# A change to a kernel

A Trainium2 kernel in Tile for eight cores. Each change is traced through the code before it is run; then its result is given, and at the end why.

## The inputs

From the reference program:

~~~python
kernel_name = 'mk_hybrid_d1_jaxref_r8_eeeca3'
~~~

The reference program's inputs, by name, type and shape, before any split over the cores:

~~~text
L0_attn_a_x: bfloat16 [4, 1024, 128]
L0_attn_a_wq: bfloat16 [128, 128]
L0_attn_a_aq: bfloat16 [16, 128]
L0_attn_a_bq: bfloat16 [128, 16]
L0_attn_a_wk: bfloat16 [128, 128]
L0_attn_a_ak: bfloat16 [16, 128]
L0_attn_a_bk: bfloat16 [128, 16]
L0_attn_a_wv: bfloat16 [128, 128]
L0_attn_a_av: bfloat16 [16, 128]
L0_attn_a_bv: bfloat16 [128, 16]
L0_attn_a_wo: bfloat16 [128, 128]
L0_attn_a_ao: bfloat16 [16, 128]
L0_attn_a_bo: bfloat16 [128, 16]
L0_attn_b_Wq: bfloat16 [128, 128]
L0_attn_b_bq: bfloat16 [128]
L0_attn_b_Wkd: bfloat16 [128, 64]
L0_attn_b_bkd: bfloat16 [64]
L0_attn_b_Wku: bfloat16 [32, 256]
L0_attn_b_bku: bfloat16 [256]
L0_attn_b_Wo: bfloat16 [128, 128]
L0_attn_b_bo: bfloat16 [128]
L0_ffn_router_w: bfloat16 [8, 128]
L0_ffn_w1: bfloat16 [8, 512, 128]
L0_ffn_w2: bfloat16 [8, 128, 512]
~~~

## The kernel

This version passes the check below. Lines that stand in the diff are not repeated here, as marked.

~~~python
import math
import ml_dtypes
import numpy as np
import concourse.bass as bass
from concourse import mybir
BF = mybir.dt.bfloat16
F32 = mybir.dt.float32
# ... lines 8 to 20 stand in the diff
    groups = [list(range(8))]
    bf = ml_dtypes.bfloat16
    eye = np.eye(128, dtype=bf)
    hm = np.zeros((128, 16), np.float32)
    for p in range(128):
        hm[p, p // 8] = 1.0
    kk = np.arange(128)[:, None]
    qq = np.arange(64)[None, :]
    dm = np.stack([(kk <= qq + 64 * p) for p in range(2)]).astype(bf)
# ... lines 30 to 390 stand in the diff
                    start=True, stop=True,
                )
# ... lines 393 to 420 stand in the diff
~~~

## The check

Each version is built for the chip and then run in the instruction-level simulator with its race detector on. The run must end, and the outputs must be finite and agree with the reference within bounds. A version can fail by a data race, a semaphore race, a deadlock, NaN or inf, wrong values, a read of memory that it has not written, or a refusal by the build. The simulator fills memory that was never written with NaN and refuses most reads of bytes that still belong to an earlier tile. Tile gives a tile its slot at its first write; tiles of one tag take their slots in the order in which the code first writes them, while other ready work may be reordered; a deadlock over slots is found when the kernel is built.

## Change 1, to the kernel above

~~~diff
--- before.py
+++ after.py
@@ -8,13 +8,29 @@
 U32 = mybir.dt.uint32
 ACT = mybir.ActivationFunctionType
 ALU = mybir.AluOpType
-AX = mybir.AxisListType
+ET = mybir.EngineType
 D = 128
 H = 16
 EPS = 1e-5
 SCALE = 1.0 / math.sqrt(8.0)
+KB = 1024
 def input_shard_spec():
     return {"L0_attn_a_x": (("core_a", "core_b"), None, None)}
+class Side:
+    def __init__(self):
+        self.q = []
+    def add(self, gen):
+        self.q.append(gen)
+    def step(self, n=1):
+        while n > 0 and self.q:
+            try:
+                next(self.q[0])
+                n -= 1
+            except StopIteration:
+                self.q.pop(0)
+    def drain(self):
+        while self.q:
+            self.step(1)
 def kernel(tc, ins, outs):
     nc = tc.nc
     out = outs[0]
@@ -30,361 +46,504 @@
     eye_d = nc.inline_tensor(eye, name="eye_c")
     hm_d = nc.inline_tensor(hm, name="hm_c")
     dm_d = nc.inline_tensor(dm, name="dm_c")
-    pid = nc.partition_id()
-    par = pid % 2
-    pair = pid - par
     with (
         tc.sbuf_pool(name="cst", bufs=1) as cst,
         tc.sbuf_pool(name="wk", bufs=2) as wk,
         tc.sbuf_pool(name="pp", bufs=1) as pp,
-        tc.psum_pool(name="psb", bufs=2) as psb,
-        tc.psum_pool(name="psa", bufs=2) as psa,
-        tc.psum_pool(name="psm", bufs=2) as psm,
+        tc.psum_pool(name="ps", bufs=1) as ps,
     ):
-        nc.scalar.preload_act_table_set("natural_log_exp_and_others")
+        cnt = {"big": 0, "hp": 0, "y": 0}
+        def big():
+            i = cnt["big"] % 3
+            cnt["big"] += 1
+            return ps.tile([128, 1024], F32, name=f"big{i}", offset=i * 4 * KB)
+        def hpt():
+            i = cnt["hp"] % 5
+            cnt["hp"] += 1
+            return ps.tile([128, 512], F32, name=f"hp{i}", offset=i * 2 * KB)
+        def yt():
+            i = cnt["y"] % 2
+            cnt["y"] += 1
+            return ps.tile([128, 2, 128], F32, name=f"y{i}", offset=(5 + i) * 2 * KB)
+        def acct():
+            return ps.tile([128, 2, H, 9], F32, name="acc", offset=12 * KB)
+        def misc(shape, dt):
+            return ps.tile(shape, dt, name="misc", offset=14 * KB)
+        def pro(i, shape, dt):
+            return ps.tile(shape, dt, name=f"pro{i}", offset=i * 2 * KB)
+        xin = ins["L0_attn_a_x"]
         xk = cst.tile([128, 8, D], BF, name="xk")
-        xin = ins["L0_attn_a_x"]
         xv = xin[0].rearrange("(k p) d -> p k d", p=128)
-        nc.sync.dma_start(out=xk[:, 0:4, :], in_=xv[:, 0:4, :])
-        nc.scalar.dma_start(out=xk[:, 4:8, :], in_=xv[:, 4:8, :])
         ident = cst.tile([128, 128], BF, name="ident")
-        nc.sync.dma_start(out=ident[:], in_=eye_d[:, :])
-        names = ["q", "k", "v", "o"]
         a4 = cst.tile([128, 128], BF, name="a4")
         b4 = cst.tile([128, 4, 32], BF, name="b4")
+        w4 = cst.tile([128, 4, 128], BF, name="w4")
+        hmt = cst.tile([128, 16], F32, name="hmt")
+        dmt = cst.tile([128, 64], BF, name="dmt")
+        xo = cst.tile([128, 4, D], BF, name="xo")
+        names = ["q", "k", "v", "o"]
         nc.vector.memset(b4[:], 0.0)
-        w4 = cst.tile([128, 4, 128], BF, name="w4")
-        for i, n in enumerate(names):
-            nc.sync.dma_start(out=w4[:, i, :], in_=ins[f"L0_attn_a_w{n}"][:, :])
-            nc.scalar.dma_start(out=a4[32 * i : 32 * i + 16, :], in_=ins[f"L0_attn_a_a{n}"][:, :])
-            nc.gpsimd.dma_start(out=b4[:, i, 0:16], in_=ins[f"L0_attn_a_b{n}"][:, :])
-        hmt = cst.tile([128, 16], F32, name="hmt")
-        nc.sync.dma_start(out=hmt[:], in_=hm_d[:, :])
-        dmt = cst.tile([128, 64], BF, name="dmt")
-        nc.sync.dma_start(out=dmt[:], in_=dm_d[bass.ds(par, 1), :, :].rearrange("a p f -> p (a f)"))
-        xo = cst.tile([128, 4, D], BF, name="xo")
+        def ld(eng, dst, src):
+            eng.dma_start(out=dst, in_=src)
+        def ldw(eng, i):
+            ld(eng, w4[:, i, :], ins[f"L0_attn_a_w{names[i]}"][:, :])
+        def lda(eng, i):
+            ld(eng, a4[32 * i : 32 * i + 16, :], ins[f"L0_attn_a_a{names[i]}"][:, :])
+        def ldb(eng, i):
+            ld(eng, b4[:, i, 0:16], ins[f"L0_attn_a_b{names[i]}"][:, :])
+        SP, AC, PL = nc.sync, nc.scalar, nc.gpsimd
+        ld(SP, xk[:, 0:4, :], xv[:, 0:4, :])
+        ld(AC, ident[:], eye_d[:, :])
+        ldw(SP, 0)
+        lda(AC, 0)
+        ldb(PL, 0)
+        ldw(SP, 1)
+        lda(AC, 1)
+        ldb(PL, 1)
+        ld(AC, xk[:, 4:8, :], xv[:, 4:8, :])
+        nc.scalar.preload_act_table_set("natural_log_exp_and_others")
+        ldb(PL, 2)
+        ldb(PL, 3)
+        ldw(SP, 2)
+        lda(SP, 2)
+        ld(SP, hmt[:], hm_d[:, :])
+        par = nc.sync.partition_id() % 2
+        ld(SP, dmt[:], dm_d[bass.ds(par, 1), :, :].rearrange("a p f -> p (a f)"))
+        ldw(SP, 3)
+        lda(SP, 3)
         xov = xin[0].rearrange("(t b a s) d -> b a s t d", b=2, a=2, s=64)
         for blk in range(2):
-            nc.sync.dma_start(
-                out=xo[64 * blk : 64 * blk + 64, :, :],
-                in_=xov[blk, bass.ds(par, 1)].rearrange("a s t d -> (a s) t d"),
+            ld(
+                SP, xo[64 * blk : 64 * blk + 64, :, :],
+                xov[blk, bass.ds(par, 1)].rearrange("a s t d -> (a s) t d"),
             )
         rw = cst.tile([8, 128], BF, name="rw")
-        nc.sync.dma_start(out=rw[:], in_=ins["L0_ffn_router_w"][:, :])
+        ld(SP, rw[:], ins["L0_ffn_router_w"][:, :])
+        w1t = cst.tile([128, 1, 4096], BF, name="w1t")
+        w2t = cst.tile([128, 4, 1024], BF, name="w2t")
+        nc.sync.dma_start_transpose(out=w1t[:], in_=ins["L0_ffn_w1"][:, :, :].rearrange("e f d -> (e f) d"))
+        nc.sync.dma_start_transpose(out=w2t[:], in_=ins["L0_ffn_w2"][:, :, :].rearrange("e d f -> (e d) f"))
         wqb = cst.tile([128, 128], BF, name="wqb")
-        nc.scalar.dma_start(out=wqb[:], in_=ins["L0_attn_b_Wq"][:, :])
+        ld(SP, wqb[:], ins["L0_attn_b_Wq"][:, :])
         wkd = cst.tile([128, 64], BF, name="wkd")
-        nc.scalar.dma_start(out=wkd[:], in_=ins["L0_attn_b_Wkd"][:, :])
+        ld(SP, wkd[:], ins["L0_attn_b_Wkd"][:, :])
         wku = cst.tile([65, 256], BF, name="wku")
-        nc.gpsimd.dma_start(out=wku[0:32, :], in_=ins["L0_attn_b_Wku"][:, :])
-        nc.gpsimd.dma_start(out=wku[32:64, :], in_=ins["L0_attn_b_Wku"][:, :])
-        nc.gpsimd.dma_start(out=wku[64:65, :], in_=ins["L0_attn_b_bku"][None, :])
+        ld(SP, wku[0:32, :], ins["L0_attn_b_Wku"][:, :])
+        ld(SP, wku[32:64, :], ins["L0_attn_b_Wku"][:, :])
+        ld(SP, wku[64:65, :], ins["L0_attn_b_bku"][None, :])
         wob = cst.tile([128, 128], BF, name="wob")
-        nc.scalar.dma_start(out=wob[:], in_=ins["L0_attn_b_Wo"][:, :])
+        ld(SP, wob[:], ins["L0_attn_b_Wo"][:, :])
         bqb = cst.tile([128, 1], BF, name="bqb")
-        nc.gpsimd.dma_start(out=bqb[:], in_=ins["L0_attn_b_bq"][:, None])
+        ld(SP, bqb[:], ins["L0_attn_b_bq"][:, None])
         bkb = cst.tile([128, 1], BF, name="bkb")
-        nc.gpsimd.dma_start(out=bkb[:], in_=ins["L0_attn_b_bku"][0:128][:, None])
+        ld(SP, bkb[:], ins["L0_attn_b_bku"][0:128][:, None])
         bkd = cst.tile([64, 1], BF, name="bkd")
-        nc.gpsimd.dma_start(out=bkd[:], in_=ins["L0_attn_b_bkd"][:, None])
+        ld(SP, bkd[:], ins["L0_attn_b_bkd"][:, None])
         bob = cst.tile([1, 128], BF, name="bob")
-        nc.gpsimd.dma_start(out=bob[:], in_=ins["L0_attn_b_bo"][None, :])
-        w1t = cst.tile([128, 1, 4096], BF, name="w1t")
-        nc.sync.dma_start_transpose(out=w1t[:], in_=ins["L0_ffn_w1"][:, :, :].rearrange("e f d -> (e f) d"))
-        w2t = cst.tile([128, 4, 1024], BF, name="w2t")
-        nc.sync.dma_start_transpose(out=w2t[:], in_=ins["L0_ffn_w2"][:, :, :].rearrange("e d f -> (e d) f"))
+        ld(SP, bob[:], ins["L0_attn_b_bo"][None, :])
         ones1 = cst.tile([1, 128], BF, name="ones1")
-        nc.vector.memset(ones1[:], 1.0)
         mhalf = cst.tile([128, 8], F32, name="mhalf")
-        nc.gpsimd.memset(mhalf[:], -0.5)
         econ = cst.tile([128, 2], F32, name="econ")
-        nc.gpsimd.memset(econ[:], math.e)
         iot = cst.tile([128, 8], F32, name="iot")
-        for e in range(8):
-            nc.gpsimd.memset(iot[:, e : e + 1], float(e))
         bkdf = cst.tile([64, 1], F32, name="bkdf")
-        nc.gpsimd.tensor_copy(bkdf[:], bkd[:])
-        p0 = [pp.tile([128, 4, 256], BF, name=f"p0_{i}") for i in range(3)]
-        p1 = [pp.tile([128, 4, 256], BF, name=f"p1_{i}") for i in range(2)]
+        epst = cst.tile([128, 1], F32, name="epst")
+        p0 = [pp.tile([128, 4, 256], BF, name=f"p0_{i}") for i in range(4)]
+        p1 = [pp.tile([128, 4, 256], BF, name=f"p1_{i}") for i in range(3)]
         p2 = [pp.tile([128, 8, 128], BF, name=f"p2_{i}") for i in range(2)]
-        p3 = pp.tile([128, 16, 128], BF, name="p3")
+        p3 = [pp.tile([128, 16, 128], BF, name=f"p3_{i}") for i in range(1)]
+        va = [cst.tile([128, 8, H, 9], BF, name=f"va{i}") for i in range(2)]
+        qm = cst.tile([128, H, 512], BF, name="qm")
+        kt = [cst.tile([128, 8, 128], BF, name=f"kt{i}") for i in range(2)]
+        xr = [cst.tile([128, 2, D], F32, name=f"xr{i}") for i in range(2)]
+        gla = [cst.tile([64, 8, 256], BF, name=f"gla{i}") for i in range(2)]
+        gl = [cst.tile([65, 4, 2, 64], BF, name=f"gl{i}") for i in range(2)]
+        bT = cst.tile([128, 128], BF, name="bT")
+        weff = cst.tile([128, 4, 128], BF, name="weff")
+        rT = cst.tile([128, 8], BF, name="rT")
+        xnT = cst.tile([128, 1024], BF, name="xnT")
+        qt = cst.tile([128, 512], BF, name="qt")
+        sched = tc.manual_schedule(engines={ET.PE, ET.Activation, ET.DVE, ET.Pool})
+        sched.__enter__()
+        nc.vector.memset(epst[:], EPS)
         for t in p1:
             nc.gpsimd.memset(t[:, :, 0:64], 0.0)
-        nc.gpsimd.memset(p3[:, :, 0:64], 0.0)
-        va = [cst.tile([128, 8, H, 9], BF, name=f"va{i}") for i in range(2)]
-        for t in va:
-            nc.gpsimd.memset(t[:, :, :, 8:9], 1.0)
-        def ln_stats(xt, n, tag):
-            st = wk.tile([128, n, 6], F32, name=f"st{tag}")
-            mv = wk.tile([128, n, 2], F32, name=f"mv{tag}")
-            rs = wk.tile([128, n], F32, name=f"rs{tag}")
-            for t in range(n):
-                nc.vector.bn_stats(st[:, t, :], xt[:, t, :])
-                nc.vector.bn_aggr(mv[:, t, :], st[:, t, :])
-            nc.vector.tensor_scalar(rs[:], mv[:, :, 1], EPS, None, op0=ALU.add)
-            nc.gpsimd.tensor_tensor(rs[:], rs[:], mhalf[:, 0:n], op=ALU.pow)
-            return mv, rs
-        def ln_T(xt, n, dst, tag):
-            mv, rs = ln_stats(xt, n, tag)
-            xn = wk.tile([128, n, D], BF, name=f"xn{tag}")
-            tp = psm.tile([128, n, 128], BF, name="misc")
-            for t in range(n):
+        nc.gpsimd.memset(va[0][:, :, :, 8:9], 1.0)
+        def init_late():
+            for t in p3:
+                nc.gpsimd.memset(t[:, :, 0:64], 0.0)
+            nc.gpsimd.memset(mhalf[:], -0.5)
+            nc.gpsimd.memset(econ[:], math.e)
+            for e in range(8):
+                nc.gpsimd.memset(iot[:, e : e + 1], float(e))
+            nc.gpsimd.memset(va[1][:, :, :, 8:9], 1.0)
+            for g in gl:
+                nc.gpsimd.memset(g[64:65], 1.0)
+            nc.gpsimd.memset(ones1[:], 1.0)
+            nc.gpsimd.tensor_copy(bkdf[:], bkd[:])
+        def ln_group(g):
+            st = wk.tile([128, 4, 6], F32, name="sta")
+            mv = wk.tile([128, 4, 2], F32, name="mva")
+            rs = wk.tile([128, 4], F32, name="rsa")
+            xn = wk.tile([128, 4, D], BF, name="xna")
+            x4 = xk[:, 4 * g : 4 * g + 4, :]
+            for t in range(4):
+                nc.vector.bn_stats(st[:, t, :], x4[:, t, :])
+                if t:
+                    nc.vector.bn_aggr(mv[:, t - 1, :], st[:, t - 1, :])
+            nc.vector.bn_aggr(mv[:, 3, :], st[:, 3, :])
+            yield
+            nc.scalar.activation(rs[:], mv[:, :, 1], ACT.Ln, bias=epst[:])
+            nc.scalar.activation(rs[:], rs[:], ACT.Exp, scale=-0.5)
+            yield
+            tp = pro(4 + g, [128, 4, 128], BF) if g == 0 else misc([128, 4, 128], BF)
+            for t in range(4):
                 nc.vector.tensor_scalar(
-                    xn[:, t, :], xt[:, t, :], mv[:, t, 0:1], rs[:, t : t + 1],
-                    op0=ALU.subtract, op1=ALU.mult,
+                    xn[:, t, :], x4[:, t, :], mv[:, t, 0:1], rs[:, t : t + 1], op0=ALU.subtract, op1=ALU.mult
                 )
                 nc.tensor.transpose(tp[:, t, :], xn[:, t, :], ident[:])
-            nc.vector.tensor_copy(dst, tp[:].rearrange("p n f -> p (n f)"))
-        bps = psm.tile([128, 128], F32, name="misc")
+                if g:
+                    yield
+            nc.vector.tensor_copy(xnT[:, 512 * g : 512 * g + 512], tp[:].rearrange("p n f -> p (n f)"))
+            yield
+        def weights_a(lst, pt):
+            for j, i in enumerate(lst):
+                nc.tensor.matmul(pt[:, j, :], lhsT=w4[:, i, :], rhs=ident[:], start=True, stop=False)
+                nc.tensor.matmul(
+                    pt[:, j, :], lhsT=a4[32 * i : 32 * i + 16, :], rhs=bT[32 * i : 32 * i + 16, :],
+                    start=False, stop=True,
+                )
+        par_pe = nc.tensor.partition_id() % 2
+        def q_proj(g, pt):
+            nc.tensor.matmul(
+                pt, lhsT=weff[:, 0, :],
+                rhs=xnT[:, 512 * g : 512 * g + 512].rearrange("p (k a s) -> p k a s", a=2, s=64)[
+                    :, :, bass.ds(par_pe, 1), :
+                ].rearrange("p k a s -> p k (a s)"),
+                start=True, stop=True,
+            )
+        def mask_q(src, h0, h1, half):
+            for h in range(h0, h1):
+                nc.vector.tensor_scalar(
+                    qm[:, h, 256 * half : 256 * half + 256], src, hmt[:, h : h + 1], None, op0=ALU.mult
+                )
+        def v_proj(g, k, pt):
+            nc.tensor.matmul(
+                pt, lhsT=xnT[:, 128 * (4 * g + k) : 128 * (4 * g + k) + 128], rhs=weff[:, 2, :], start=True, stop=True
+            )
+        lg0 = ln_group(0)
+        next(lg0)
+        bps = pro(0, [128, 128], F32)
         nc.tensor.matmul(bps[:], lhsT=b4[:].rearrange("p a b -> p (a b)"), rhs=ident[:], start=True, stop=True)
-        bT = cst.tile([128, 128], BF, name="bT")
         nc.scalar.mul(bT[:], bps[:], 1.0 / 16.0)
-        weff = cst.tile([128, 4, 128], BF, name="weff")
-        for i in range(4):
-            wps = psm.tile([128, 128], F32, name="misc")
-            nc.tensor.matmul(wps[:], lhsT=w4[:, i, :], rhs=ident[:], start=True, stop=False)
-            nc.tensor.matmul(
-                wps[:], lhsT=a4[32 * i : 32 * i + 16, :], rhs=bT[32 * i : 32 * i + 16, :],
-                start=False, stop=True,
-            )
-            nc.scalar.copy(weff[:, i, :], wps[:])
-        rps = psm.tile([128, 8], F32, name="misc")
-        nc.tensor.matmul(rps[:], lhsT=rw[:], rhs=ident[0:8, 0:8], start=True, stop=True)
-        rT = cst.tile([128, 8], BF, name="rT")
-        nc.scalar.copy(rT[:], rps[:])
-        qm = [cst.tile([128, H, 512], BF, name=f"qm{i}") for i in range(1)]
-        kt = [cst.tile([128, 8, 128], BF, name=f"kt{i}") for i in range(2)]
-        def mask_q(qmt, qt, lo, hi):
-            for h in range(H):
-                nc.vector.tensor_scalar(
-                    qmt[:, h, lo:hi], qt, hmt[:, h : h + 1], None, op0=ALU.mult
-                )
-        def attn_half(half, qmt, ktt, vat, finish):
-            q0 = half * 256
-            acc = psa.tile([128, 2, H, 9], F32, name="acc")
-            units = []
+        next(lg0)
+        wps = pro(1, [128, 2, 128], F32)
+        weights_a([0, 1], wps)
+        nc.scalar.copy(weff[:, 0:2, :], wps[:])
+        wps2 = pro(2, [128, 1, 128], F32)
+        weights_a([2], wps2)
+        next(lg0)
+        qp = pro(0, [128, 256], F32)
+        q_proj(0, qp[:])
+        kp = pro(3, [128, 512], F32)
+        nc.tensor.matmul(kp[:], lhsT=weff[:, 1, :], rhs=xnT[:, 0:512], start=True, stop=True)
+        nc.scalar.copy(kt[0][:, 0:4, :].rearrange("p k s -> p (k s)"), kp[:])
+        nc.vector.tensor_copy(qt[:, 0:256], qp[:])
+        nc.scalar.copy(weff[:, 2:3, :], wps2[:])
+        vp = pro(1, [128, 4, 128], F32)
+        for k in range(4):
+            v_proj(0, k, vp[:, k, :])
+        mask_q(qt[:, 0:256], 0, 4, 0)
+        nc.scalar.copy(va[0][:, 0:4, :, 0:8], vp[:].rearrange("p k (h d) -> p k h d", h=H))
+        def startup2():
+            for h in range(4, 16, 2):
+                mask_q(qt[:, 0:256], h, h + 2, 0)
+                yield
+            init_late()
+            yield from ln_group(1)
+            kp = misc([128, 512], F32)
+            nc.tensor.matmul(kp[:], lhsT=weff[:, 1, :], rhs=xnT[:, 512:1024], start=True, stop=True)
+            yield
+            nc.vector.tensor_copy(kt[0][:, 4:8, :].rearrange("p k s -> p (k s)"), kp[:])
+            yield
+            qp = misc([128, 256], F32)
+            q_proj(1, qp[:])
+            yield
+            nc.vector.tensor_copy(qt[:, 256:512], qp[:])
+            yield
+            for h in range(0, 8, 2):
+                mask_q(qt[:, 256:512], h, h + 2, 1)
+                yield
+            vp = misc([128, 4, 128], F32)
+            for k in range(4):
+                v_proj(1, k, vp[:, k, :])
+            yield
+            nc.vector.tensor_copy(va[0][:, 4:8, :, 0:8], vp[:].rearrange("p k (h d) -> p k h d", h=H))
+            yield
+            for h in range(8, 16, 2):
+                mask_q(qt[:, 256:512], h, h + 2, 1)
+                yield
+            wps = misc([128, 1, 128], F32)
+            weights_a([3], wps)
+            yield
+            nc.vector.tensor_copy(weff[:, 3:4, :], wps[:])
+            yield
+            rps = misc([128, 8], F32)
+            nc.tensor.matmul(rps[:], lhsT=rw[:], rhs=ident[0:8, 0:8], start=True, stop=True)
+            yield
+            nc.vector.tensor_copy(rT[:], rps[:])
+            yield
+        pc = [0, 0, 0, 0]
+        def units_of(half):
+            u = []
             for kb in range(4 * half):
                 for g in range(4):
-                    units.append((kb, None, range(4 * g, 4 * g + 4)))
+                    u.append((half, kb, None, range(4 * g, 4 * g + 4)))
             for r in range(4):
                 nh = (4, 4, 8, 16)[r]
                 for g in range(16 // nh):
-                    units.append((4 * half + r, r, range(nh * g, nh * g + nh)))
-            cnt = [0, 0, 0]
-            pend = []
-            first = [True]
-            def av(u):
-                kb, r, heads, pt = u
+                    u.append((half, 4 * half + r, r, range(nh * g, nh * g + nh)))
+            return u
+        def attention(ktt, vat, side, rate, after):
+            units = units_of(0) + units_of(1)
+            n_u = len(units)
+            sps, pts, accs = {}, {}, {}
+            def views(u, sp):
+                half, kb, r, heads = u
+                nh = len(heads)
+                if r == 1:
+                    v = sp[:].rearrange("p (b f) -> p b f", b=2)[:, :, 0:384].rearrange("p b (j n) -> p b j n", j=2)
+                    return v, (lambda j: v[:, j // 2, j % 2, :])
+                v = sp[:].rearrange("p (j n) -> p j n", j=nh)
+                return v, (lambda j: v[:, j, :])
+            def scores(i):
+                half, kb, r, heads = units[i]
+                n = 256 if r is None else 256 - 64 * r
+                sp = sps[i] = big()
+                _, sv = views(units[i], sp)
+                hi = 256 * half + 256
                 for j, h in enumerate(heads):
-                    if r in (None, 0, 1):
+                    nc.tensor.matmul(sv(j), lhsT=ktt[:, kb, :], rhs=qm[:, h, hi - n : hi], start=True, stop=True)
+            def softexp(i):
+                half, kb, r, heads = units[i]
+                nh = len(heads)
+                sp = sps.pop(i)
+                v, _ = views(units[i], sp)
+                ty = r or 0
+                pool = (p0, p1, p2, p3)[ty]
+                pt = pts[i] = pool[pc[ty] % len(pool)]
+                pc[ty] += 1
+                if ty == 1:
+                    o = pt[:, :, 64:256].rearrange("p (b j) n -> p b j n", b=2)
+                    dg = pt[:, :, 64:128]
+                elif ty == 3:
+                    o = pt[:, :, 64:128]
+                    dg = o
+                else:
+                    o = pt[:]
+                    dg = pt[:, :, 0:64]
+                nc.scalar.activation(o, v, ACT.Exp, scale=SCALE)
+                if r is not None:
+                    nc.vector.tensor_tensor(
+                        dg, dg, dmt[:].unsqueeze(1).to_broadcast([128, nh, 64]), op=ALU.mult
+                    )
+            def av(i):
+                half, kb, r, heads = units[i]
+                pt = pts.pop(i)
+                first = half not in accs
+                if first:
+                    accs[half] = acct()
+                acc = accs[half]
+                for j, h in enumerate(heads):
+                    if (r or 0) < 2:
                         blocks = [(0, pt[:, j, 0:128]), (1, pt[:, j, 128:256])]
                     else:
                         blocks = [(1, pt[:, j, :])]
                     for t, ap in blocks:
                         nc.tensor.matmul(
                             acc[:, t, h, :], lhsT=ap, rhs=vat[:, kb, h, :],
-                            start=first[0], stop=(kb == 4 * half + 3), skip_group_check=True,
+                            start=first, stop=(kb == 4 * half + 3), skip_group_check=True,
                         )
-                        first[0] = False
-            for kb, r, heads in units:
-                nh = len(heads)
-                sp = psb.tile([128, 1024], F32, name="big")
-                n = 256 if r is None else 256 - 64 * r
-                if r == 1:
-                    svm = sp[:].rearrange("p (b f) -> p b f", b=2)[:, :, 0:384].rearrange(
-                        "p b (j n) -> p b j n", j=2
-                    )
-                    sv = lambda j: svm[:, j // 2, j % 2, :]
-                else:
-                    s3 = sp[:].rearrange("p (j n) -> p j n", j=nh)
-                    sv = lambda j: s3[:, j, :]
-                for j, h in enumerate(heads):
-                    nc.tensor.matmul(
-                        sv(j), lhsT=ktt[:, kb, :], rhs=qmt[:, h, q0 + 256 - n : q0 + 256],
-                        start=True, stop=True,
-                    )
-                if r in (None, 0):
-                    pt = p0[cnt[0] % 3]
-                    cnt[0] += 1
-                    nc.scalar.activation(pt[:], s3, ACT.Exp, scale=SCALE)
-                    dg = pt[:, :, 0:64]
-                elif r == 1:
-                    pt = p1[cnt[1] % 2]
-                    cnt[1] += 1
-                    nc.scalar.activation(
-                        pt[:, :, 64:256].rearrange("p (b j) n -> p b j n", b=2), svm, ACT.Exp, scale=SCALE
-                    )
-                    dg = pt[:, :, 64:128]
-                elif r == 2:
-                    pt = p2[cnt[2] % 2]
-                    cnt[2] += 1
-                    nc.scalar.activation(pt[:], s3, ACT.Exp, scale=SCALE)
-                    dg = pt[:, :, 0:64]
-                else:
-                    pt = p3
-                    nc.scalar.activation(pt[:, :, 64:128], s3, ACT.Exp, scale=SCALE)
-                    dg = pt[:, :, 64:128]
-                if r is not None:
-                    nc.vector.tensor_tensor(
-                        dg, dg, dmt[:].unsqueeze(1).to_broadcast([128, nh, 64]), op=ALU.mult
-                    )
-                pend.append((kb, r, heads, pt))
-                if len(pend) > 1:
-                    av(pend.pop(0))
-            while pend:
-                av(pend.pop(0))
-            finish(half, acc)
-        def ctx_out(half, acc, wo_ap, xres, bias):
+                        first = False
+                if i + 1 == n_u or units[i + 1][0] != half:
+                    after(half, acc)
+            scores(0)
+            scores(1)
+            for i in range(n_u):
+                if units[i][0] == 1 and units[i - 1][0] == 0:
+                    side.drain()
+                softexp(i)
+                if i + 2 < n_u:
+                    scores(i + 2)
+                if i >= 1:
+                    av(i - 1)
+                side.step(rate(i))
+            av(n_u - 1)
+        def post_attn(half, acc, wo_ap, res, bias):
             rc = wk.tile([128, 2, H, 1], F32, name="rc")
             nc.vector.reciprocal(rc[:], acc[:, :, :, 8:9])
             cx = wk.tile([128, 2, H, 8], BF, name="cx")
             nc.vector.tensor_tensor(
                 cx[:], acc[:, :, :, 0:8], rc[:].to_broadcast([128, 2, H, 8]), op=ALU.mult
             )
-            tp = psm.tile([128, 2, 128], BF, name="misc")
+            def rest():
+                yield
+                tp = misc([128, 2, 128], BF)
+                for t in range(2):
+                    nc.tensor.transpose(tp[:, t, :], cx[:, t].rearrange("p h d -> p (h d)"), ident[:])
+                cT = wk.tile([128, 2, 128], BF, name="cT")
+                nc.vector.tensor_copy(cT[:], tp[:])
+                yield
+                yp = misc([128, 2, 128], F32)
+                for t in range(2):
+                    if bias is not None:
+                        nc.tensor.matmul(yp[:, t, :], lhsT=ones1[:], rhs=bias, start=True, stop=False)
+                    nc.tensor.matmul(yp[:, t, :], lhsT=cT[:, t, :], rhs=wo_ap, start=bias is None, stop=True)
+                nc.vector.tensor_tensor(xr[half][:], yp[:], res, op=ALU.add)
+                yield
+            return rest()
+        def ln_T(xt, dst, tag):
+            st = wk.tile([128, 2, 6], F32, name=f"st{tag}")
+            mv = wk.tile([128, 2, 2], F32, name=f"mv{tag}")
+            rs = wk.tile([128, 2], F32, name=f"rs{tag}")
+            xn = wk.tile([128, 2, D], BF, name=f"xn{tag}")
             for t in range(2):
-                nc.tensor.transpose(tp[:, t, :], cx[:, t].rearrange("p h d -> p (h d)"), ident[:])
-            cT = wk.tile([128, 2, 128], BF, name="cT")
-            nc.vector.tensor_copy(cT[:], tp[:])
-            yp = psm.tile([128, 2, 128], F32, name="misc")
+                nc.vector.bn_stats(st[:, t, :], xt[:, t, :])
             for t in range(2):
-                if bias is not None:
-                    nc.tensor.matmul(yp[:, t, :], lhsT=ones1[:], rhs=bias, start=True, stop=False)
-                nc.tensor.matmul(yp[:, t, :], lhsT=cT[:, t, :], rhs=wo_ap, start=bias is None, stop=True)
-            return yp
-        def moe_half(xr, tag):
-            xT = wk.tile([128, 256], BF, name=f"xT{tag}")
-            ln_T(xr, 2, xT[:], "m")
-            lp = psm.tile([128, 2, 8], F32, name="misc")
+                nc.vector.bn_aggr(mv[:, t, :], st[:, t, :])
+            nc.vector.tensor_scalar(rs[:], mv[:, :, 1], EPS, None, op0=ALU.add)
+            nc.gpsimd.tensor_tensor(rs[:], rs[:], mhalf[:, 0:2], op=ALU.pow)
+            yield
+            yield
+            for t in range(2):
+                nc.vector.tensor_scalar(
+                    xn[:, t, :], xt[:, t, :], mv[:, t, 0:1], rs[:, t : t + 1], op0=ALU.subtract, op1=ALU.mult
+                )
+            yield
+            tp = misc([128, 2, 128], BF)
+            for t in range(2):
+                nc.tensor.transpose(tp[:, t, :], xn[:, t, :], ident[:])
+            nc.vector.tensor_copy(dst, tp[:].rearrange("p n f -> p (n f)"))
+            yield
+        def pre_moe(half, box):
+            xT = wk.tile([128, 256], BF, name="xT")
+            comb = wk.tile([128, 2, 8], F32, name="comb")
+            box.append((xT, comb))
+            yield from ln_T(xr[half], xT[:], "m")
+            lp = misc([128, 2, 8], F32)
             for t in range(2):
                 nc.tensor.matmul(lp[:, t, :], lhsT=xT[:, 128 * t : 128 * t + 128], rhs=rT[:], start=True, stop=True)
             lg = wk.tile([128, 2, 8], F32, name="lg")
             nc.vector.tensor_copy(lg[:], lp[:])
+            yield
             mx = wk.tile([128, 2, 8], F32, name="mx")
             ix = wk.tile([128, 2, 8], U32, name="ix")
+            dd = wk.tile([128, 2], F32, name="dd")
+            ed = wk.tile([128, 2], F32, name="ed")
             for t in range(2):
                 nc.vector.max(mx[:, t, :], lg[:, t, :])
+            nc.vector.tensor_tensor(dd[:], mx[:, :, 1], mx[:, :, 0], op=ALU.subtract)
+            nc.gpsimd.tensor_tensor(ed[:], econ[:], dd[:], op=ALU.pow)
+            for t in range(2):
                 nc.vector.max_index(ix[:, t, :], mx[:, t, :], lg[:, t, :])
+            yield
             ixf = wk.tile([128, 2, 8], F32, name="ixf")
             nc.vector.tensor_copy(ixf[:], ix[:])
-            g = wk.tile([128, 2, 2], F32, name="g")
-            dd = wk.tile([128, 2], F32, name="dd")
-            nc.vector.tensor_tensor(dd[:], mx[:, :, 1], mx[:, :, 0], op=ALU.subtract)
-            ed = wk.tile([128, 2], F32, name="ed")
-            nc.gpsimd.tensor_tensor(ed[:], econ[:], dd[:], op=ALU.pow)
-            nc.vector.tensor_scalar(g[:, :, 1], ed[:], 1.0, None, op0=ALU.add)
-            nc.vector.reciprocal(g[:, :, 0], g[:, :, 1])
-            nc.vector.tensor_tensor(g[:, :, 1], g[:, :, 0], ed[:], op=ALU.mult)
-            comb = wk.tile([128, 2, 8], F32, name="comb")
+            o1 = wk.tile([128, 2, 8], F32, name="o1")
             oh = wk.tile([128, 2, 8], F32, name="oh")
             ib = iot[:].unsqueeze(1).to_broadcast([128, 2, 8])
-            nc.vector.tensor_tensor(comb[:], ib, ixf[:, :, 0:1].to_broadcast([128, 2, 8]), op=ALU.is_equal)
+            nc.vector.tensor_tensor(o1[:], ib, ixf[:, :, 0:1].to_broadcast([128, 2, 8]), op=ALU.is_equal)
             nc.vector.tensor_tensor(oh[:], ib, ixf[:, :, 1:2].to_broadcast([128, 2, 8]), op=ALU.is_equal)
-            nc.vector.tensor_tensor(comb[:], comb[:], g[:, :, 0:1].to_broadcast([128, 2, 8]), op=ALU.mult)
-            nc.vector.tensor_tensor(oh[:], oh[:], g[:, :, 1:2].to_broadcast([128, 2, 8]), op=ALU.mult)
-            nc.vector.tensor_tensor(comb[:], comb[:], oh[:], op=ALU.add)
-            def second(e, hT):
-                yp = psa.tile([128, 2, 128], F32, name="acc")
+            yield
+            g = wk.tile([128, 2, 2], F32, name="g")
+            nc.vector.tensor_tensor(oh[:], oh[:], ed[:].unsqueeze(2).to_broadcast([128, 2, 8]), op=ALU.mult)
+            nc.vector.tensor_scalar(g[:, :, 1], ed[:], 1.0, None, op0=ALU.add)
+            nc.vector.tensor_tensor(o1[:], o1[:], oh[:], op=ALU.add)
+            nc.vector.reciprocal(g[:, :, 0], g[:, :, 1])
+            yield
+            nc.vector.tensor_tensor(comb[:], o1[:], g[:, :, 0:1].to_broadcast([128, 2, 8]), op=ALU.mult)
+            yield
+        def moe(half, xT, comb, side, rate):
+            hps, hts, ys = {}, {}, {}
+            def mm1(g):
+                e, c2 = g // 2, g % 2
+                hp = hps[g] = hpt()
+                for c in range(2):
+                    f0 = 512 * e + 256 * c2 + 128 * c
+                    nc.tensor.matmul(
+                        hp[:, 256 * c : 256 * c + 256], lhsT=w1t[:, 0, f0 : f0 + 128], rhs=xT[:], start=True, stop=True
+                    )
+            def mm2(g):
+                e, c2 = g // 2, g % 2
+                hT = hts.pop(g)
+                if c2 == 0:
+                    ys[e] = yt()
+                y = ys[e]
                 for t in range(2):
-                    for c in range(4):
+                    for c in range(2):
                         nc.tensor.matmul(
-                            yp[:, t, :], lhsT=hT[:, c, 128 * t : 128 * t + 128],
-                            rhs=w2t[:, c, 128 * e : 128 * e + 128], start=c == 0, stop=c == 3,
+                            y[:, t, :], lhsT=hT[:, c, 128 * t : 128 * t + 128],
+                            rhs=w2t[:, 2 * c2 + c, 128 * e : 128 * e + 128],
+                            start=(c2 == 0 and t == 0 and c == 0), stop=(c2 == 1 and c == 1), skip_group_check=True,
                         )
-                for t in range(2):
-                    nc.vector.scalar_tensor_tensor(
-                        xr[:, t, :], yp[:, t, :], comb[:, t, e : e + 1], xr[:, t, :], op0=ALU.mult, op1=ALU.add
-                    )
-            pend = []
-            for e in range(8):
-                hp = psb.tile([128, 1024], F32, name="big")
-                for c in range(4):
-                    nc.tensor.matmul(
-                        hp[:, 256 * c : 256 * c + 256],
-                        lhsT=w1t[:, 0, 512 * e + 128 * c : 512 * e + 128 * c + 128], rhs=xT[:],
-                        start=True, stop=True,
-                    )
-                hT = wk.tile([128, 4, 256], BF, name="hT", bufs=3)
-                nc.scalar.activation(hT[:], hp[:].rearrange("p (c n) -> p c n", c=4), ACT.Gelu)
-                pend.append((e, hT))
-                if len(pend) > 1:
-                    second(*pend.pop(0))
-            while pend:
-                second(*pend.pop(0))
-        xnT = cst.tile([128, 1024], BF, name="xnT")
-        for g in range(2):
-            ln_T(xk[:, 4 * g : 4 * g + 4, :], 4, xnT[:, 512 * g : 512 * g + 512], "a")
-        par_pe = nc.tensor.partition_id() % 2
-        qps = psm.tile([128, 512], F32, name="misc")
-        nc.tensor.matmul(
-            qps[:], lhsT=weff[:, 0, :],
-            rhs=xnT[:].rearrange("p (k a s) -> p k a s", a=2, s=64)[:, :, bass.ds(par_pe, 1), :].rearrange(
-                "p k a s -> p k (a s)"
-            ),
-            start=True, stop=True,
-        )
-        qt = cst.tile([128, 512], BF, name="qt")
-        nc.vector.tensor_copy(qt[:], qps[:])
-        for g in range(2):
-            kps = psm.tile([128, 512], F32, name="misc")
-            nc.tensor.matmul(kps[:], lhsT=weff[:, 1, :], rhs=xnT[:, 512 * g : 512 * g + 512], start=True, stop=True)
-            nc.scalar.copy(kt[0][:, 4 * g : 4 * g + 4, :].rearrange("p k s -> p (k s)"), kps[:])
-            vps = psm.tile([128, 4, 128], F32, name="misc")
-            for k in range(4):
-                nc.tensor.matmul(
-                    vps[:, k, :], lhsT=xnT[:, 128 * (4 * g + k) : 128 * (4 * g + k) + 128], rhs=weff[:, 2, :],
-                    start=True, stop=True,
-                )
-            nc.scalar.copy(
-                va[0][:, 4 * g : 4 * g + 4, :, 0:8], vps[:].rearrange("p k (h d) -> p k h d", h=H)
-            )
-        mask_q(qm[0], qt[:], 0, 512)
-        xr = [cst.tile([128, 2, D], F32, name=f"xr{i}") for i in range(2)]
-        def finish_a(half, acc):
-            yp = ctx_out(half, acc, weff[:, 3, :], None, None)
-            nc.vector.tensor_tensor(xr[half][:], yp[:], xo[:, 2 * half : 2 * half + 2, :], op=ALU.add)
-        for half in range(2):
-            attn_half(half, qm[0], kt[0], va[0], finish_a)
-        gla = [cst.tile([64, 8, 256], BF, name=f"gla{i}") for i in range(2)]
-        gl = [cst.tile([65, 4, 2, 64], BF, name=f"gl{i}") for i in range(2)]
-        for g in gl:
-            nc.vector.memset(g[64:65], 1.0)
-        pair_v = nc.vector.partition_id()
-        pair_v = pair_v // 2
-        for half in range(2):
-            moe_half(xr[half], half)
+                if c2 == 1:
+                    for t in range(2):
+                        nc.vector.scalar_tensor_tensor(
+                            xr[half][:, t, :], y[:, t, :], comb[:, t, e : e + 1], xr[half][:, t, :],
+                            op0=ALU.mult, op1=ALU.add,
+                        )
+            for g in range(3):
+                mm1(g)
+            for g in range(16):
+                hp = hps.pop(g)
+                hT = hts[g] = wk.tile([128, 2, 256], BF, name="hT", bufs=4)
+                nc.scalar.activation(hT[:], hp[:].rearrange("p (c n) -> p c n", c=2), ACT.Gelu)
+                if g + 3 < 16:
+                    mm1(g + 3)
+                if g >= 1:
+                    mm2(g - 1)
+                side.step(rate(g))
+            mm2(15)
+        pair_v = nc.vector.partition_id() // 2
+        def latent(half):
             x3T = wk.tile([128, 256], BF, name="x3T")
-            ln_T(xr[half], 2, x3T[:], "b")
-            lp = psm.tile([64, 256], F32, name="misc")
+            yield from ln_T(xr[half], x3T[:], "b")
+            lp = misc([64, 256], F32)
             nc.tensor.matmul(lp[:], lhsT=wkd[:], rhs=x3T[:], start=True, stop=True)
             gm = wk.tile([64, 256], BF, name="gm")
             nc.scalar.activation(gm[:], lp[:], ACT.Gelu, bias=bkdf[:])
-            qps = psm.tile([128, 256], F32, name="misc")
+            yield
+            cm = tc.collective(replica_groups=groups, shared_outs=[gla[half][:]], sems=1)
+            cc = cm.__enter__()
+            (recv,) = cc.sems
+            n = cc.remote_dma_broadcast_einops(gla[half][:], gm[:], remote_sem=recv, repeat="R p f -> S p R f")
+            cc.wait_inc(recv, n, acquire=[gla[half][:]])
+            cm.__exit__(None, None, None)
+            qps = misc([128, 256], F32)
             nc.tensor.matmul(qps[:], lhsT=wqb[:], rhs=x3T[:], start=True, stop=True)
             qtb = wk.tile([128, 256], BF, name="qtb")
             nc.vector.tensor_scalar(qtb[:], qps[:], bqb[:, 0:1], None, op0=ALU.add)
-            mask_q(qm[0], qtb[:], 256 * half, 256 * half + 256)
-            with tc.collective(replica_groups=groups, shared_outs=[gla[half][:]], sems=1) as cc:
-                (recv,) = cc.sems
-                n = cc.remote_dma_broadcast_einops(
-                    gla[half][:], gm[:], remote_sem=recv, repeat="R p f -> S p R f"
-                )
-                cc.wait_inc(recv, n, acquire=[gla[half][:]])
+            yield
+            for h in range(0, 16, 2):
+                mask_q(qtb[:], h, h + 2, half)
+                yield
             nc.vector.tensor_copy(
                 gl[half][0:64].rearrange("p k a s -> p a k s"),
                 gla[half][:].rearrange("p (c a) (k s) -> p c a k s", a=2, s=64)[:, bass.ds(pair_v, 1)].rearrange(
                     "p c a k s -> p (c a) k s"
                 ),
             )
-            kps = psm.tile([128, 512], F32, name="misc")
+            yield
+            kps = misc([128, 512], F32)
             nc.tensor.matmul(
-                kps[:], lhsT=wku[0:64, 0:128], rhs=gl[half][0:64].rearrange("p k a s -> p (k a s)"), start=True, stop=True
+                kps[:], lhsT=wku[0:64, 0:128], rhs=gl[half][0:64].rearrange("p k a s -> p (k a s)"),
+                start=True, stop=True,
             )
             nc.vector.tensor_scalar(
-                kt[1][:, 4 * half : 4 * half + 4, :].rearrange("p k s -> p (k s)"), kps[:],
-                bkb[:, 0:1], None, op0=ALU.add,
-            )
-            vps = psm.tile([128, 4, 128], F32, name="misc")
+                kt[1][:, 4 * half : 4 * half + 4, :].rearrange("p k s -> p (k s)"), kps[:], bkb[:, 0:1], None,
+                op0=ALU.add,
+            )
+            yield
+            vps = misc([128, 4, 128], F32)
             for k in range(4):
                 nc.tensor.matmul(
                     vps[:, k, :], lhsT=gl[half][:, k].rearrange("p a s -> p (a s)"), rhs=wku[:, 128:256],
@@ -393,28 +552,57 @@
             nc.vector.tensor_copy(
                 va[1][:, 4 * half : 4 * half + 4, :, 0:8], vps[:].rearrange("p k (h d) -> p k h d", h=H)
             )
-        def finish_b(half, acc):
-            yp = ctx_out(half, acc, wob[:], None, bob[:])
-            nc.vector.tensor_tensor(xr[half][:], yp[:], xr[half][:], op=ALU.add)
-        for half in range(2):
-            attn_half(half, qm[0], kt[1], va[1], finish_b)
+            yield
         ob = [cst.tile([128, 8, 2, 128], BF, name=f"ob{i}") for i in range(2)]
         ov = out.rearrange("c (f t b a s) d -> f b a s c t d", f=2, t=2, b=2, a=2, s=64)
-        for half in range(2):
-            moe_half(xr[half], half + 2)
+        def output(half):
             om = wk.tile([128, 2, 128], BF, name="om")
             nc.vector.tensor_copy(om[:], xr[half][:])
-            with tc.collective(replica_groups=groups, shared_outs=[ob[half][:]], sems=1) as cc:
-                (recv,) = cc.sems
-                n = cc.remote_dma_broadcast_einops(
-                    ob[half][:].rearrange("p r t d -> p r (t d)"), om[:].rearrange("p t d -> p (t d)"),
-                    remote_sem=recv, repeat="R p f -> S p R f",
-                )
-                cc.wait_inc(recv, n, acquire=[ob[half][:]])
+            yield
+            cm = tc.collective(replica_groups=groups, shared_outs=[ob[half][:]], sems=1)
+            cc = cm.__enter__()
+            (recv,) = cc.sems
+            n = cc.remote_dma_broadcast_einops(
+                ob[half][:].rearrange("p r t d -> p r (t d)"), om[:].rearrange("p t d -> p (t d)"),
+                remote_sem=recv, repeat="R p f -> S p R f",
+            )
+            cc.wait_inc(recv, n, acquire=[ob[half][:]])
+            cm.__exit__(None, None, None)
+            yield
             obv = ob[half][:].rearrange("p (c a) t d -> p a c t d", a=2)
             for blk in range(2):
                 for a in range(2):
                     for t in range(2):
-                        (nc.sync if a == 0 else nc.scalar).dma_start(
+                        nc.sync.dma_start(
                             out=ov[half, blk, a][:, :, t], in_=obv[64 * blk : 64 * blk + 64, a, :, t]
                         )
+            yield
+        side = Side()
+        side.add(startup2())
+        boxes = [[], []]
+        def after_a(half, acc):
+            side.add(post_attn(half, acc, weff[:, 3, :], xo[:, 2 * half : 2 * half + 2, :], None))
+            side.add(pre_moe(half, boxes[half]))
+        attention(kt[0], va[0], side, lambda i: 3 if i < 11 else 1, after_a)
+        moe(0, *boxes[0][0], side, lambda g: 1)
+        side.drain()
+        side.add(latent(0))
+        moe(1, *boxes[1][0], side, lambda g: 1 if g < 12 else 2)
+        side.drain()
+        lat1 = latent(1)
+        for _ in range(5):
+            next(lat1)
+        side.add(lat1)
+        boxes = [[], []]
+        def after_b(half, acc):
+            side.add(post_attn(half, acc, wob[:], xr[half][:], bob[:]))
+            side.add(pre_moe(half, boxes[half]))
+        attention(kt[1], va[1], side, lambda i: 2 if i < 11 else 1, after_b)
+        moe(0, *boxes[0][0], side, lambda g: 1)
+        side.drain()
+        side.add(output(0))
+        moe(1, *boxes[1][0], side, lambda g: 1)
+        side.drain()
+        side.add(output(1))
+        side.drain()
+        sched.__exit__(None, None, None)
~~~

### Trace

1. Hunks in order.
 - Header: drops `AX`, adds `ET`, `KB`, and class `Side`, a queue of generators stepped in turn.
 - PSUM: three pools become one pool `ps` with explicit byte offsets: `big0..2` at 0, 4, 8 KiB; `hp0..4` at 0 to 8 KiB; `y0`, `y1` at 10 and 12 KiB; `acc` at 12 KiB; `misc` at 14 KiB; `pro0..4` at 0 to 8 KiB.
 - Loads: reordered over SP, ACT and Pool; `par` now comes from SP's partition id.
 - SBUF: `p0` to 4 buffers, `p1` to 3, `qm` one tile `[128, 16, 512]`, plus `epst`; constant memsets moved into `init_late`.
 - Compute: wrapped in `tc.manual_schedule` for PE, ACT, DVE and Pool. LN, projections and masks are split into a prologue and generator `startup2`. Attention looks two score units ahead.
 - MoE: 16 half-expert groups, `hT` with 4 buffers. `latent` and `output` become generators holding the collectives.
 - Tail: calls that add generators to `side` and set step rates.

2. PSUM offsets. One partition has 16 KiB in 2 KiB banks. `big2` covers 8 to 12 KiB, `acc` is 2·16·9·4 = 1152 bytes in the bank at 12 KiB, and `misc` is the last bank. In attention these are disjoint. In the MoE the `hp` tiles take banks 0 to 4, `y0` bank 5 and `y1` bank 6, which is the bank of `acc`. Does `y1` land on a live accumulator? `post_attn` emits `nc.vector.reciprocal(rc[:], acc[:, :, :, 8:9])` and the multiply into `cx` at call time, not inside `rest()`, and `after` is called in `av` before `moe` starts. The last reads of `acc` precede `y1` in the code.

3. Rotation of `big`. Before the loop `scores(0)` and `scores(1)` take slots 0 and 1. Trip 0 runs `softexp(0)`, then `scores(2)` takes slot 2. Trip 1 runs `softexp(1)`, then `scores(3)` takes slot 0, whose reader `softexp(0)` was emitted a trip earlier. Trip 35 gives `scores(37)`, the last. No slot waits on a later instruction, so there is no cycle here.

4. Prologue. `next(lg0)` three times reaches the statistics, then `rs`, then transposes and the copy to `xnT[:, 0:512]`. `weff[:, 0:2]` is copied before `q_proj(0, …)` reads `weff[:, 0]` and the K projection reads `weff[:, 1]`. `weff[:, 2:3]` is copied before `v_proj`. `qt[:, 0:256]` is copied from `qp`. Then `mask_q(qt[:, 0:256], 0, 4, 0)` writes `qm[:, h, 0:256]` for h = 0, 1, 2, 3 only. The four-head limit is the point to follow: who writes the other twelve heads?

5. The writer is the first loop in `startup2`: `for h in range(4, 16, 2): mask_q(qt[:, 0:256], h, h + 2, 0)` with a `yield` after each pair. `side.add(startup2())` only creates the generator; its body does not start until `side.step` calls `next`. Between that line and `attention(kt[0], va[0], side, …)` nothing steps `side`; only `boxes` and `after_a` are defined. On entry to `attention`, heads 4 to 15 of `qm` have therefore no write in the code's order.

6. Units of half 0. `range(4 * half)` is empty, so unit 0 is r = 0, heads 0 to 3; unit 1 heads 4 to 7; unit 2 heads 8 to 11; unit 3 heads 12 to 15; then four units of r = 1, two of r = 2, one of r = 3: 11 in all. Half 1 has 16 + 11 = 27, total 38.

7. The reads. `attention` runs `scores(0)` and `scores(1)` before the loop. For unit 1: half = 0, r = 0, n = 256, hi = 256, so the matmuls take `rhs=qm[:, h, hi - n : hi]` = `qm[:, h, 0:256]` for h = 4, 5, 6, 7. The first `side.step(rate(i))` stands at the end of trip 0. Are those bytes written by any other line first? The other writes to `qm` are `mask_q(qt[:, 256:512], …, 1)` later in `startup2`, and those in `latent`, far later. `qm` has no memset; the tile is only allocated by `cst.tile`. So the reads of heads 4 to 7 come before every write of them.

8. Further trips. Trip 0 emits `scores(2)` on heads 8 to 11, still before any step. Then three steps mask heads 4 to 9. Trip 1 emits `scores(3)` on heads 12 to 15, unmasked; three more steps then mask heads 10 to 15. Twelve of sixteen heads are thus read unwritten in units 1 to 3. Unit 4 (r = 1, heads 0 to 3) and later units of half 0 find their masks.

9. Could scheduling save it? A dependency between a matmul and a later write of its operand is a write after read, so the mask must follow the matmul rather than precede it; `manual_schedule` covers PE and DVE besides. No lawful order places the mask of head 4 before the score that reads it. The memory has no earlier tile in it that would matter: `cst` has one buffer per name, and `qm` was never written there.

10. Other lookaheads, briefly. `scores(11)` at trip 9 reads heads 0 to 3 in half 1 after 27 steps. `startup2` uses 6 for masks, 7 for `ln_group(1)`, 2 for K, 2 for Q, so pairs 0-1 and 2-3 are steps 18 and 19: written in time. `side.drain()` at trip 11 finishes the rest before K block 4 of half 1 is read. From trip 11 on there are 27 steps against 3 + 9 needed by `post_attn` and `pre_moe`, so `boxes[0][0]` exists when `moe(0, …)` is called. In the second attention all half-0 masks come from `latent(0)`, drained beforehand, so the same gap does not recur there.

11. Weighing. The SBUF space taken is far from the limit, and the PSUM slots show no cycle in the printed lines. The fault in steps 5 to 8 is met on every schedule, at the second score unit, and reads bytes of `qm` that no instruction has written. The NaN there would spread through `nc.scalar.activation(o, v, ACT.Exp, scale=SCALE)`, but the unwritten read comes first. The forecast is a failure as a read of never-written memory, with NaN on the way as the lesser reading of the same fault.

Verdict before the run: it reads memory that it has not written, or goes out of bounds (chance of passing: 4 in 100).

### Result

The version failed with a data race.

~~~text
concourse.bass_interp.WorkerRaceCondition: Worker process crashed during simulation: 1 (exit code 1), 2 (exit code 1), 3 (exit code 1), 4 (exit code 1), 5 (exit code 1), 6 (exit code 1), 7 (exit code 1), 8 (exit code 1)
Worker 1 raised bass_rust.PsumBankConflict: PSUM bank conflict (core 0): PE WRITE(pro1_219) and the earlier PE WRITE(pro1_219) both use PSUM bank 1, partitions 0-31, and nothing orders them: the earlier instruction is PE instruction #6 and engine PE is only synchronized with PE instructions through #2. PSUM collision: two Tensor Engine matmuls from different row tiles (stationary operands at SBUF partitions 0 and 32, tiling mode 32x128) write the same PSUM bank quadrant (partitions 0-127 and 0-127) without ordering. The PE array runs different row tiles of one tiling mode concurrently; on trn2 [cut]
Prior Instruction I-221 :  PE Matmult wait:S[Activation_88]>=1 out=[dt.float32@pro1_219_set:[[256, 128], [1, 128]]] in=[dt.bfloat16@bT_188_set:[[128, 16], [1, 128]], dt.bfloat16@a4_108_set:[[128, 16], [1, 128]]] start_tensor_calc=False stop_tensor_calc=True tile_size=(32, 128) tile_position=(0, 0) ldweights=False  layer=timed_kernel
Current Instruction I-223 :  PE Matmult out=[dt.float32@pro1_219_set+128:[[256, 128], [1, 128]]] in=[dt.bfloat16@bT_188_set+4096:[[128, 16], [1, 128]], dt.bfloat16@a4_108_set+4096:[[128, 16], [1, 128]]] start_tensor_calc=False stop_tensor_calc=True tile_size=(32, 128) tile_position=(32, 0) ldweights=False  update:S[PE_88]+=4 layer=timed_kernel
Prior Instruction Traceback:
File "kernel.py", line 240, in kernel
weights_a([0, 1], wps)
File "kernel.py", line 211, in weights_a
nc.tensor.matmul(
~~~

## Trying a fix

The message sets PE matmul I-221 against I-223: tile_position (0, 0) and (32, 0), both writing `pro1_219` in PSUM bank 1. `weights_a([0, 1], wps)` issues the products from `a4[0:16]` and `a4[32:48]` into columns 0 to 127 and 128 to 255 of one 1 KiB tile. Queue order does not keep different row tiles apart, and Tile adds nothing to it. The change set this off by packing two weights where the old loop took one `misc` tile each. Each needs its own bank; `pro5` is free in the prologue, which uses 0 to 4. Weights 2 and 3 already stand alone. The patch also cures the separate fault of trace steps 5 to 8: `scores(1)` to `scores(3)` read heads that no mask has written, so six side steps must precede `attention`.

~~~diff
--- before.py
+++ after.py
@@ -237,7 +237,8 @@
         nc.scalar.mul(bT[:], bps[:], 1.0 / 16.0)
         next(lg0)
-        wps = pro(1, [128, 2, 128], F32)
-        weights_a([0, 1], wps)
-        nc.scalar.copy(weff[:, 0:2, :], wps[:])
+        for i in range(2):
+            wps = pro((1, 5)[i], [128, 1, 128], F32)
+            weights_a([i], wps)
+            nc.scalar.copy(weff[:, i : i + 1, :], wps[:])
         wps2 = pro(2, [128, 1, 128], F32)
         weights_a([2], wps2)
@@ -580,4 +581,5 @@
         side = Side()
         side.add(startup2())
+        side.step(6)
         boxes = [[], []]
         def after_a(half, acc):
~~~

Row tiles 0 and 32 now write banks 1 and 5, so their overlap collides nowhere; later users of those banks wait for the ACT copies. Six steps write the pairs from heads 4-5 to 14-15 before the first score, and every later side step only moves earlier. No SBUF is added, and PSUM offsets stay inside 16 KiB. The remaining risk is a further race in the collectives or in the placed tiles, hidden so far by the early stop. Chance of passing: 77 in 100.

The patched version passed the check.

The pass bears out separate banks for weights 0 and 1 and six early mask steps, which give up interleaving those masks with the first units; neither hunk was tested alone, and no chip ran it. Both faults are cured. "six side steps must precede `attention`" is too strong: `scores(1)` needs two in all, `scores(2)` four and `scores(3)` six, and trip 0 gives three before `scores(3)`, so four ahead of `attention` would do. "every later side step only moves earlier" fails after the drain at trip 11, where steps keep their trips.

## Why change 1 failed

The Trainium skill's PSUM page says that different row tiles may not write one bank at the same time and that software must order them. The conflict is per bank and quadrant, so disjoint columns do not help. Before the change, each weight had its own `misc` tile, with two buffers and a `nc.scalar.copy` before a slot came round again.

The second fault has a simpler rule: a generator body writes nothing until it is stepped. The old kernel called `mask_q(qm[0], qt[:], 0, 512)` for all sixteen heads before its first score.

The page reports error 1004 or wrong sums on trn2 for such row-tile writes. Here a full-height matmul stands between the pair. No chip ran this version, so harm there is unclear.

The trace in hindsight. What step 4 states is true, but it missed the reported fault. It checked that `weff[:, 0:2]` is copied before use, and did not expand `weights_a([0, 1], wps)` to ask which row tiles write its bank. Step 2 compared banks only between tiles.

Step 11 therefore forecast the wrong failure: these matmuls stand in the prologue, before `attention`, so they are met before any score.

The fault of steps 5 to 9 follows from the printed lines, but the first run stopped too early to show it. The patched version steps the masks first and passed, so no run shows that fault alone. The step counts in step 10 hold on a recount for change 1. Its `side.drain()` at trip 11 has nothing left to finish, since the 31 steps of `startup2` run out in trip 10. In the patched version `startup2` stands six steps further on at each trip until it runs out, which is still safe.

To carry over. When separate PSUM tiles are merged into one bank, list the start partition of every stationary operand with fewer than 128 rows that writes there; two different row tiles of one tiling mode in one bank and quadrant need an order beyond the PE queue, or a bank each. When writes move into a generator, count the steps taken before each read.
